# Recommendation kernel: bias and head loads regrouped across the DMA queues, ScalarE's first split moved earlier, and TensorE's last two steps merged bank by bank

A Trainium2 kernel in raw Bass, reviewed for correctness before it was run.

## The reference

~~~python
import numpy as np
import jax
import jax.numpy as jnp
def _softmax(x, axis=-1):
    return jax.nn.softmax(x, axis=axis)
def _gelu(x):
    return jax.nn.gelu(x, approximate=True)
def _silu(x):
    return jax.nn.silu(x)
def _sigmoid(x):
    return jax.nn.sigmoid(x)
def _layernorm(x, axis=-1, eps=1e-5):
    m = jnp.mean(x, axis=axis, keepdims=True)
    v = jnp.var(x, axis=axis, keepdims=True)
    return (x - m) / jnp.sqrt(v + eps)
def _scatter_add(tgt, idx, src, axis=0):
    return tgt.at[idx].add(src)
def _segment_sum(src, seg, n):
    return jax.ops.segment_sum(src, seg, n)
kernel_name = 'mk_rec_standalone_d1_rec_33904f'
def setup_inputs(seed: int = 0):
    np.random.seed(seed)
    _w = jnp.asarray
    def _rec_inputs():
        import jax
        import jax.numpy as jnp
        _rk = jax.random.key(seed)
        r_dense_features = -0.0115869 + 1.00573 * jax.random.normal(jax.random.fold_in(_rk, 1), (1024, 13), jnp.float32)
        r_sparse_features = jnp.stack([jax.random.randint(jax.random.fold_in(jax.random.fold_in(_rk, 2), 0), (1024,), 11, 10000, jnp.int32), jax.random.randint(jax.random.fold_in(jax.random.fold_in(_rk, 2), 1), (1024,), 1, 10000, jnp.int32), jax.random.randint(jax.random.fold_in(jax.random.fold_in(_rk, 2), 2), (1024,), 0, 9999, jnp.int32), jax.random.randint(jax.random.fold_in(jax.random.fold_in(_rk, 2), 3), (1024,), 5, 10000, jnp.int32), jax.random.randint(jax.random.fold_in(jax.random.fold_in(_rk, 2), 4), (1024,), 2, 9999, jnp.int32), jax.random.randint(jax.random.fold_in(jax.random.fold_in(_rk, 2), 5), (1024,), 2, 9998, jnp.int32), jax.random.randint(jax.random.fold_in(jax.random.fold_in(_rk, 2), 6), (1024,), 10, 9994, jnp.int32)], axis=1)
        return r_dense_features, r_sparse_features
    r_dense_features, r_sparse_features = _rec_inputs()
    def _L0_rec_setup():
        import jax, jax.numpy as jnp
        import numpy as np
        B = 2048
        D_DENSE = 13
        F = 7
        CARD = 10000
        E = 64
        D_OUT = 32
        S_OUT = 32
        D_HID = 2 * D_OUT
        S_HID = 2 * S_OUT
        CONCAT = D_OUT + F * S_OUT
        P_IN = CONCAT * CONCAT
        P_HID = 512
        key = jax.random.key(seed)
        ks = jax.random.split(key, 18)
        s = 0.05
        return {'dense_features': jax.random.normal(ks[0], (B, D_DENSE), dtype=jnp.float32), 'sparse_features': jax.random.randint(ks[1], (B, F), 0, CARD, dtype=jnp.int64), 'tokenizers': jnp.arange(CARD, dtype=jnp.int64), 'emb_tables': jax.random.normal(ks[2], (F, CARD, E), dtype=jnp.float32) * s, 'dw1': jax.random.normal(ks[3], (D_DENSE, D_HID), dtype=jnp.float32) * s, 'db1': jnp.zeros((D_HID,), dtype=jnp.float32), 'dw2': jax.random.normal(ks[4], (D_HID, D_OUT), dtype=jnp.float32) * s, 'db2': jnp.zeros((D_OUT,), dtype=jnp.float32), 'sw1': jax.random.normal(ks[5], (F, E, S_HID), dtype=jnp.float32) * s, 'sb1': jnp.zeros((F, S_HID), dtype=jnp.float32), 'sw2': jax.random.normal(ks[6], (F, S_HID, S_OUT), dtype=jnp.float32) * s, 'sb2': jnp.zeros((F, S_OUT), dtype=jnp.float32), 'pw1': jax.random.normal(ks[7], (P_IN, P_HID), dtype=jnp.float32) * s, 'pb1': jnp.zeros((P_HID,), dtype=jnp.float32), 'pw2': jax.random.normal(ks[8], (P_HID, 1), dtype=jnp.float32) * s, 'pb2': jnp.zeros((1,), dtype=jnp.float32)}
    _L0_rec_all = _L0_rec_setup()
    _L0_rec_in = {k: v for k, v in _L0_rec_all.items() if k in ('tokenizers', 'emb_tables', 'dw1', 'db1', 'dw2', 'db2', 'sw1', 'sb1', 'sw2', 'sb2', 'pw1', 'pb1', 'pw2', 'pb2', )}
    del _L0_rec_all
    return {
        "r_dense_features": r_dense_features,
        "r_sparse_features": r_sparse_features,
        "L0_rec_tokenizers": _L0_rec_in["tokenizers"],
        "L0_rec_emb_tables": _L0_rec_in["emb_tables"],
        "L0_rec_dw1": _L0_rec_in["dw1"],
        "L0_rec_db1": _L0_rec_in["db1"],
        "L0_rec_dw2": _L0_rec_in["dw2"],
        "L0_rec_db2": _L0_rec_in["db2"],
        "L0_rec_sw1": _L0_rec_in["sw1"],
        "L0_rec_sb1": _L0_rec_in["sb1"],
        "L0_rec_sw2": _L0_rec_in["sw2"],
        "L0_rec_sb2": _L0_rec_in["sb2"],
        "L0_rec_pw1": _L0_rec_in["pw1"],
        "L0_rec_pb1": _L0_rec_in["pb1"],
        "L0_rec_pw2": _L0_rec_in["pw2"],
        "L0_rec_pb2": _L0_rec_in["pb2"],
    }
def reference(r_dense_features, r_sparse_features, L0_rec_tokenizers, L0_rec_emb_tables, L0_rec_dw1, L0_rec_db1, L0_rec_dw2, L0_rec_db2, L0_rec_sw1, L0_rec_sb1, L0_rec_sw2, L0_rec_sb2, L0_rec_pw1, L0_rec_pb1, L0_rec_pw2, L0_rec_pb2):
    import jax
    import jax.numpy as jnp
    def _L0_rec_ref(dense_features, sparse_features, tokenizers, emb_tables, dw1, db1, dw2, db2, sw1, sb1, sw2, sb2, pw1, pb1, pw2, pb2):
        import jax, jax.numpy as jnp
        import numpy as np
        B = 2048
        D_DENSE = 13
        F = 7
        CARD = 10000
        E = 64
        D_OUT = 32
        S_OUT = 32
        D_HID = 2 * D_OUT
        S_HID = 2 * S_OUT
        CONCAT = D_OUT + F * S_OUT
        P_IN = CONCAT * CONCAT
        P_HID = 512
        dense_out = jnp.maximum(dense_features @ dw1 + db1, 0.0) @ dw2 + db2
        matches = sparse_features[:, :, None] == tokenizers[None, None, :]
        idx = jnp.argmax(matches, axis=2)
        gathered = emb_tables[jnp.arange(emb_tables.shape[0])[None, :], idx]
        h = jnp.maximum(jnp.einsum('bfe,feh->bfh', gathered, sw1) + sb1, 0.0)
        sparse_out = jnp.einsum('bfh,fho->bfo', h, sw2) + sb2
        concat = jnp.concatenate([dense_out, sparse_out.reshape(sparse_out.shape[0], -1)], axis=1)
        outer = jnp.einsum('bi,bj->bij', concat, concat)
        flattened = outer.reshape(concat.shape[0], -1)
        logits = jnp.maximum(flattened @ pw1 + pb1, 0.0) @ pw2 + pb2
        return jax.nn.sigmoid(logits).squeeze()
    y = _L0_rec_ref(r_dense_features, r_sparse_features, L0_rec_tokenizers, L0_rec_emb_tables, L0_rec_dw1, L0_rec_db1, L0_rec_dw2, L0_rec_db2, L0_rec_sw1, L0_rec_sb1, L0_rec_sw2, L0_rec_sb2, L0_rec_pw1, L0_rec_pb1, L0_rec_pw2, L0_rec_pb2)
    return y
_drawn_inputs = setup_inputs
def setup_inputs(seed=0):
    import zlib
    import numpy as np
    out = dict(_drawn_inputs(seed))
    spreads = {'L0_rec_db1': (0.0, 0.8),
     'L0_rec_db2': (0.0, 0.5),
     'L0_rec_sb1': (0.0, 0.8),
     'L0_rec_sb2': (0.0, 0.1),
     'L0_rec_pb1': (0.0, 0.601)}
    factors = {'r_dense_features': 5.045,
     'L0_rec_emb_tables': 8.0,
     'L0_rec_dw1': 5.487,
     'L0_rec_dw2': 5.428,
     'L0_rec_sw1': 8.0,
     'L0_rec_sw2': 2.789,
     'L0_rec_pw2': 3.244}
    for name, (base, spread) in spreads.items():
        noise = np.random.default_rng([zlib.crc32(name.encode()), seed]).standard_normal(out[name].shape)
        drawn = base * np.exp(spread * noise) if base else spread * noise
        out[name] = jnp.asarray(drawn.astype(out[name].dtype))
    for name, factor in factors.items():
        out[name] = (out[name] * factor).astype(out[name].dtype)
    return out
~~~

## The kernel before

This version passed the check below.

~~~python
from contextlib import ExitStack
import concourse.bass as bass
from concourse import mybir
ALU = mybir.AluOpType
ACT = mybir.ActivationFunctionType
AX_X = mybir.AxisListType.X
F32 = mybir.dt.float32
F32R = mybir.dt.float32r
I32 = mybir.dt.int32
U32 = mybir.dt.uint32
P = 128
def rec_kernel(nc, dense, sparse, tokens, emb, dw1, db1, dw2, db2, sw1, sb1, sw2, sb2, pw1, pb1, pw2, pb2, out):
    B, D_DENSE = dense.shape
    F, CARD, E = emb.shape
    S_OUT = sw2.shape[2]
    C = (F + 1) * S_OUT
    N_HID = pw1.shape[1]
    BT = B // P
    HALF = 512
    NH = B // HALF
    NT = N_HID // P
    PAIRS = (F + 1) // 2
    SLOT = E
    assert E == sw1.shape[2] == dw1.shape[1] and 2 * E == P and C == 2 * P and dw2.shape[1] == S_OUT
    assert NT * NH == 8 and BT * P == B
    BLOCK, GROUP = "block", "group"
    N_BLOCKS = C // 64
    ROUNDS = ([((BLOCK, 32), z, 4) for z in range(N_BLOCKS)]
              + [((GROUP, 64), k, 8) for k in range(4)]
              + [((GROUP, 128), k, 16) for k in range(4)])
    TAIL = [((GROUP, m), 0, m // 2) for m in (16, 8, 4, 2)] + [((GROUP, 1), 0, 2)]
    BLOCK_STEPS = 4
    FIRST_64, FIRST_128, FIRST_TAIL = 16, 48, 112
    TAIL_ROUND = len(ROUNDS)
    ROUNDS = ROUNDS + TAIL
    STEPS = sum(n for _, _, n in ROUNDS)
    SQUARES, LAST = STEPS - 2, STEPS - 1
    PARK_AFTER = BLOCK_STEPS
    N_EARLY = 2
    W_RING = 4
    CHUNK = 1000
    N_CHUNKS = CARD // CHUNK
    TOK_P = 80
    Q = BT * F
    assert CARD % CHUNK == 0 and CARD % TOK_P == 0 and STEPS == 129
    with ExitStack() as ctx:
        def sb(name, shape, dt=F32):
            return ctx.enter_context(nc.sbuf_tensor(name, shape, dt))
        def sem(name):
            return ctx.enter_context(nc.semaphore(name))
        c_dram = nc.dram_tensor("features_dram", (C, B), F32, kind="Internal")
        psum = ctx.enter_context(nc.psum_tensor("psum", [P, 8, HALF], F32))
        query = sb("query", [P, BT, F], I32)
        query_hi = sb("query_hi", [P, BT, F], I32)
        query_lo = sb("query_lo", [P, BT, F], I32)
        query_hi_f = sb("query_hi_f", [P, BT, F])
        query_lo_f = sb("query_lo_f", [P, BT, F])
        valid = sb("valid", [P, BT, F])
        found = sb("found", [P, BT, F])
        table_start = sb("table_start", [P, BT, F], I32)
        row = sb("row", [P, BT, F], U32)
        tok = sb("tok", [TOK_P, CARD // TOK_P], I32)
        tok_want = sb("tok_want", [TOK_P, CARD // TOK_P], I32)
        tok_bad = sb("tok_bad", [TOK_P, CARD // TOK_P])
        tok_bad_any = sb("tok_bad_any", [TOK_P, 1])
        ones = sb("ones", [P, 1])
        bad_count = sb("bad_count", [1, 1], I32)
        tok_all = sb("tok_all", [P, CHUNK], I32)
        rank_i = sb("rank_i", [P, CHUNK], I32)
        chunk_best = sb("chunk_best", [P, Q])
        best = sb("best", [P, Q])
        dense_in = sb("dense_in", [P, BT, D_DENSE])
        tower_in = sb("tower_in", [P, BT, F + 1, E])
        ident = sb("ident", [P, P])
        w1 = sb("w1", [P, PAIRS, P])
        w2 = sb("w2", [P, PAIRS, 2 * S_OUT])
        w2_lane = sb("w2_lane", [P, 2, P])
        bias1 = sb("bias1", [P, PAIRS])
        bias2 = sb("bias2", [2 * S_OUT, PAIRS])
        bias_lane = sb("bias_lane", [P, 2])
        tower_in_t = sb("tower_in_t", [P, PAIRS, B])
        hidden = sb("hidden", [P, 4, B])
        tok_hi = hidden[:, 0, 0:CHUNK].bitcast(I32)
        tok_lo = hidden[:, 1, 0:CHUNK].bitcast(I32)
        rank = hidden[:, 2, 0:CHUNK]
        match = hidden[:, 3, 0:CHUNK]
        feat = sb("feat", [P, 2, B])
        staged = sb("staged", [P, 2, B])
        cur = sb("cur", [P, 2, B])
        prod = sb("prod", [P, 2, 2, B])
        x_head = sb("x_head", [P, 2, 2, B], F32R)
        x_tail = sb("x_tail", [P, 2, 2, B], F32R)
        w_ij = sb("w_ij", [P, W_RING, 2, N_HID])
        w_ji = sb("w_ji", [P, W_RING, 2, N_HID])
        w_head = sb("w_head", [P, 2, 2, N_HID], F32R)
        w_tail = sb("w_tail", [P, 2, 2, N_HID], F32R)
        head_b1 = sb("head_b1", [P, NT])
        head_w2 = sb("head_w2", [P, NT])
        head_b2 = sb("head_b2", [1, 1])
        parked = sb("parked", [P, 4, HALF])
        summed = tower_in_t[:, 0:2, :].rearrange("p a (b n) -> p (a b) n", n=HALF)
        score = tower_in_t[:, 2, :].rearrange("p (h n) -> p h n", n=HALF)
        result = sb("result", [1, B])
        sigmoid_warm = sb("sigmoid_warm", [1, 1])
        query_loaded = sem("query_loaded")
        tok_loaded = sem("tok_loaded")
        dense_loaded = sem("dense_loaded")
        w1_loaded = sem("w1_loaded")
        w2_loaded = sem("w2_loaded")
        bias_loaded = sem("bias_loaded")
        head_loaded = sem("head_loaded")
        pool_consts = sem("pool_consts")
        zeroed = sem("zeroed")
        dve_step = sem("dve_step")
        tok_checked = sem("tok_checked")
        bad_summed = sem("bad_summed")
        bad_ready = sem("bad_ready")
        chunk_loaded = sem("chunk_loaded")
        chunk_used = sem("chunk_used")
        gen_step = sem("gen_step")
        rows_ready = sem("rows_ready")
        gathered = [sem(f"gathered_{p}") for p in range(PAIRS)]
        dense_placed = sem("dense_placed")
        ones_ready = sem("ones_ready")
        transposed = sem("transposed")
        in_t_ready = [sem(f"in_t_ready_{h}") for h in range(NH)]
        layer1_done = sem("layer1_done")
        hidden_ready = [sem(f"hidden_ready_{h}") for h in range(NH)]
        layer2_done = sem("layer2_done")
        feat_ready = [sem(f"feat_ready_{h}") for h in range(NH)]
        w2_lane_ready = sem("w2_lane_ready")
        seed_done = sem("seed_done")
        seeded = sem("seeded")
        feat_stored = [sem(f"feat_stored_{p}") for p in range(PAIRS)]
        staged_loaded = sem("staged_loaded")
        staged_free = sem("staged_free")
        lower_spread = sem("lower_spread")
        w_loaded = [sem(f"w_loaded_{s}") for s in range(W_RING)]
        w_summed = sem("w_summed")
        prod_ready = sem("prod_ready")
        w_head_ready = sem("w_head_ready")
        x_head_ready = sem("x_head_ready")
        w_tail_ready = sem("w_tail_ready")
        x_tail_ready = sem("x_tail_ready")
        steps_done = sem("steps_done")
        bank_done = sem("bank_done")
        bank_closed = sem("bank_closed")
        bank_parked = sem("bank_parked")
        bank_summed = sem("bank_summed")
        bank_relu = sem("bank_relu")
        score_step = sem("score_step")
        logits_done = sem("logits_done")
        result_ready = sem("result_ready")
        result_stored = sem("result_stored")
        W_DMAS = 3 * 16
        ST_DMAS = 5 * 16
        def lanes(kind, upper, lower):
            how, m = kind
            if how == BLOCK:
                return [[upper, 32], [8 * lower, 4]]
            by_group = [2 * m * (upper + lower), P // m]
            return [[upper, m], by_group] if m >= 64 else [by_group, [upper, m]]
        def w_step_loads(eng, kind, start, t, slot, tiles=2):
            m = kind[1]
            origin = start * (C + 1)
            for u in range(tiles):
                ij = bass.AP(pw1.tensor, (origin + (t + u) * C + m) * N_HID,
                             [[s * N_HID, n] for s, n in lanes(kind, 1, C)] + [[1, N_HID]])
                eng.dma_start(w_ij[:, slot, u, :], ij).then_inc(w_loaded[slot], 16)
            ji = bass.AP(pw1.tensor, (origin + m * C + t) * N_HID,
                         [[s * N_HID, n] for s, n in lanes(kind, C, 1)] + [[1, tiles * N_HID]])
            eng.dma_start(w_ji[:, slot, 0:tiles, :].rearrange("p u n -> p (u n)"), ji).then_inc(w_loaded[slot], 16)
        def feat_rows(offset, pattern):
            return bass.AP(c_dram, offset * B, [[s * B, n] for s, n in pattern] + [[1, B]])
        def stage_round(eng, kind, k, number):
            how, m = kind
            start = k * 64 if how == BLOCK else 0
            if not (isinstance(number, int) and number == 1):
                eng.wait_ge(staged_free, number - 1)
            eng.dma_start(staged[:, 0, :], feat_rows(start + m, lanes(kind, 1, 0))).then_inc(staged_loaded, 16)
            for q in range(4):
                if how == BLOCK:
                    lower = feat_rows(start, [[1, 32]])
                elif m == 128:
                    lower = feat_rows(k * 32, [[1, 32]])
                elif m == 64:
                    lower = feat_rows(k * 16, [[1, 16], [128, 2]])
                else:
                    lower = feat_rows(64 * q, [[2 * m, 32 // m], [1, m]])
                eng.dma_start(staged[32 * q:32 * q + 32, 1, :], lower).then_inc(staged_loaded, 16)
        def spread_mask(kind, t):
            how, m = kind
            if how == BLOCK:
                return [8 * (lane % 4) + t for lane in range(32)]
            if m == 128:
                return [t] * 32
            if m == 64:
                return [2 * t + lane % 2 for lane in range(32)]
            return [lane // m * m + t for lane in range(32)]
        BIAS_DMAS = 2 * (PAIRS + 1) + 5
        END_ORDER = [4, 5, 6, 7, 0, 1, 2, 3]
        SEED_BANK = 4
        def cols(h):
            return slice(h * HALF, (h + 1) * HALF)
        def block_lanes(p):
            return slice(64 * (p % 2), 64 * (p % 2) + 64)
        def tower_bank(p, h):
            return 2 * p + h
        block = ctx.enter_context(nc.Block())
        @block.sync
        def _(sp):
            sp.dma_start(query[:], sparse.rearrange("(p t) f -> p t f", t=BT)).then_inc(query_loaded, 16)
            sp.dma_start(tok[:], tokens.rearrange("(p n) -> p n", p=TOK_P)).then_inc(tok_loaded, 16)
            sp.dma_start(dense_in[:], dense.rearrange("(p t) d -> p t d", t=BT)).then_inc(dense_loaded, 16)
            sp.wait_ge(zeroed, 2)
            sp.dma_start(w1[0:D_DENSE, 0, 0:SLOT], dw1).then_inc(w1_loaded, 16)
            sp.dma_start(w1[SLOT:P, :, SLOT:P], sw1[0:F:2].rearrange("f e h -> e f h")).then_inc(w1_loaded, 16)
            sp.dma_start(w1[0:SLOT, 1:PAIRS, 0:SLOT], sw1[1:F:2].rearrange("f e h -> e f h")).then_inc(w1_loaded, 16)
            for s in range(F + 1):
                at = SLOT * (s % 2)
                sp.dma_start(w2[at:at + SLOT, s // 2, S_OUT * (s % 2):S_OUT * (s % 2 + 1)],
                             dw2 if s == 0 else sw2[s - 1]).then_inc(w2_loaded, 16)
            for slot in range(BLOCK_STEPS):
                w_step_loads(sp, (BLOCK, 32), 0, 2 * slot, slot)
            for z in range(1, N_BLOCKS):
                for slot in range(BLOCK_STEPS):
                    sp.wait_ge(w_tail_ready, z * BLOCK_STEPS + slot + 1 - W_RING)
                    w_step_loads(sp, (BLOCK, 32), z * 64, 2 * slot, slot)
                    if slot == 0:
                        sp.wait_ge(feat_stored[z], 16)
                        if z == N_BLOCKS - 1:
                            sp.wait_ge(feat_stored[0], 16)
                        stage_round(sp, (BLOCK, 32), z, z)
            for m, n, first, before in ((64, 8, FIRST_64, N_BLOCKS), (128, 16, FIRST_128, N_BLOCKS + 4)):
                with sp.Fori(0, 4) as k:
                    for s in range(n):
                        sp.wait_ge(w_tail_ready, k * n + (first + s + 1 - W_RING))
                        w_step_loads(sp, (GROUP, m), 0, k * (2 * n) + 2 * s, s % W_RING)
                        if s == 0:
                            stage_round(sp, (GROUP, m), k, k + before)
            step = FIRST_TAIL
            for number, (kind, _k, n) in enumerate(TAIL[:-1], TAIL_ROUND):
                for s in range(n):
                    sp.wait_ge(w_tail_ready, step + 1 - W_RING)
                    w_step_loads(sp, kind, 0, 2 * s, step % W_RING)
                    if s == 0:
                        stage_round(sp, kind, 0, number)
                    step += 1
            sp.wait_ge(w_tail_ready, SQUARES + 1 - W_RING)
            for h in range(2):
                jj = bass.AP(pw1.tensor, h * P * (C + 1) * N_HID, [[(C + 1) * N_HID, P], [1, N_HID]])
                sp.dma_start(w_ij[:, SQUARES % W_RING, h, :], jj).then_inc(w_loaded[SQUARES % W_RING], 16)
            sp.wait_ge(w_tail_ready, LAST + 1 - W_RING)
            w_step_loads(sp, (GROUP, 1), 0, 0, LAST % W_RING, tiles=1)
            stage_round(sp, (GROUP, 1), 0, len(ROUNDS) - 1)
            sp.wait_ge(result_ready, NH)
            sp.dma_start(out.rearrange("(a n) -> a n", a=1), result[:]).then_inc(result_stored, 16)
            sp.wait_ge(result_stored, 16)
        @block.gpsimd
        def _(pool):
            nc.gpsimd.iota(tok_want[:], [[1, CARD // TOK_P]], base=0, channel_multiplier=CARD // TOK_P
                           ).then_inc(pool_consts, 1)
            nc.gpsimd.iota(table_start[:], [[0, BT], [CARD, F]], base=0, channel_multiplier=0
                           ).then_inc(pool_consts, 1)
            nc.gpsimd.memset(w1[:], 0.0).then_inc(zeroed, 1)
            nc.gpsimd.memset(w2[:], 0.0).then_inc(zeroed, 1)
            nc.gpsimd.iota(rank_i[:], [[-1, CHUNK]], base=CARD, channel_multiplier=0).then_inc(pool_consts, 1)
            nc.gpsimd.memset(ident[:], 0.0).then_inc(pool_consts, 1)
            pool.wait_ge(pool_consts, 4)
            nc.gpsimd.affine_select(out=ident[:], in_=ident[:], compare_op=ALU.not_equal, fill=1.0, base=0,
                                    pattern=[[-1, P]], channel_multiplier=1).then_inc(pool_consts, 1)
            pool.wait_ge(bad_ready, 1)
            bad = pool.value_load(bad_count[0:1, 0:1], min_val=0, max_val=TOK_P)
            with pool.If(bad > 0):
                with pool.Fori(0, N_CHUNKS) as ch:
                    chunk = bass.AP(tokens.tensor, ch * CHUNK, [[0, P], [1, CHUNK]])
                    pool.dma_start(tok_all[:], chunk).then_inc(chunk_loaded, 16)
                    pool.wait_ge(chunk_used, ch + 1)
            emb_rows = emb.rearrange("f c e -> (f c) e")
            pool.wait_ge(rows_ready, 1)
            for f in range(F):
                for t in range(BT):
                    pool.indirect_dma_start(
                        out=tower_in[:, t, f + 1, :], out_offset=None, in_=emb_rows,
                        in_offset=bass.IndirectOffsetOnAxis(ap=row[:, t, f:f + 1], axis=0),
                    ).then_inc(gathered[(f + 1) // 2], 16)
        @block.scalar
        def _(act):
            act.dma_start(bias1[0:SLOT, 0:1], db1.rearrange("(p a) -> p a", a=1)).then_inc(bias_loaded, 16)
            act.dma_start(bias1[SLOT:P, 0:1], sb1[0:1].rearrange("f h -> h f")).then_inc(bias_loaded, 16)
            for p in range(1, PAIRS):
                act.dma_start(bias1[:, p:p + 1], sb1[2 * p - 1:2 * p + 1].rearrange("f (h a) -> (f h) a", a=1)
                              ).then_inc(bias_loaded, 16)
            act.dma_start(bias2[0:S_OUT, 0:1], db2.rearrange("(p a) -> p a", a=1)).then_inc(bias_loaded, 16)
            act.dma_start(bias2[S_OUT:2 * S_OUT, 0:1], sb2[0:1].rearrange("f h -> h f")).then_inc(bias_loaded, 16)
            for p in range(1, PAIRS):
                act.dma_start(bias2[:, p:p + 1], sb2[2 * p - 1:2 * p + 1].rearrange("f (h a) -> (f h) a", a=1)
                              ).then_inc(bias_loaded, 16)
            act.dma_start(bias_lane[:, 0:1], bass.AP(sb2.tensor, 0, [[1, S_OUT], [0, P // S_OUT], [1, 1]])
                          ).then_inc(bias_loaded, 16)
            for q in range(P // S_OUT):
                act.dma_start(bias_lane[S_OUT * q:S_OUT * (q + 1), 1:2], db2.rearrange("(p a) -> p a", a=1)
                              ).then_inc(bias_loaded, 16)
            with nc.allow_non_contiguous_dma(reason="512 values each"):
                act.dma_start(head_b1[:], pb1.rearrange("(t p) -> p t", p=P)).then_inc(head_loaded, 16)
                act.dma_start(head_w2[:], pw2.rearrange("(t p) a -> p (t a)", p=P)).then_inc(head_loaded, 16)
            act.dma_start(head_b2[:], pb2.rearrange("(p a) -> p a", a=1)).then_inc(head_loaded, 16)
            act.wait_ge(ones_ready, 1)
            nc.scalar.activation(sigmoid_warm[:], ones[0:1, :], ACT.Sigmoid)
            act.wait_ge(bias_loaded, 16 * BIAS_DMAS)
            def tower_pieces(pairs, halves):
                pieces = [(p, h) for p in pairs for h in halves]
                tower_hidden(pieces)
                tower_features(pieces)
            def tower_hidden(pieces):
                for p, h in pieces:
                    act.wait_ge(transposed, NH * p + h + 1)
                    nc.scalar.copy(tower_in_t[:, p, cols(h)], psum[:, tower_bank(p, h), :]).then_inc(in_t_ready[h], 1)
                for p, h in pieces:
                    act.wait_ge(layer1_done, NH * p + h + 1)
                    nc.scalar.activation(hidden[:, p, cols(h)], psum[:, tower_bank(p, h), :], ACT.Relu,
                                         bias=bias1[:, p:p + 1]).then_inc(hidden_ready[h], 1)
            def tower_features(pieces):
                for p, h in pieces:
                    act.wait_ge(layer2_done, NH * p + h + 1)
                    nc.scalar.activation(feat[block_lanes(p), p // 2, cols(h)],
                                         psum[0:2 * S_OUT, tower_bank(p, h), :], ACT.Identity,
                                         bias=bias2[:, p:p + 1]).then_inc(feat_ready[h], 1)
            def store_features(p):
                for h in range(NH):
                    act.wait_ge(feat_ready[h], p + 1)
                act.dma_start(feat_rows(64 * p, [[1, 64]]), feat[block_lanes(p), p // 2, :]
                              ).then_inc(feat_stored[p], 16)
            tower_hidden([(0, 0)])
            for n in range(2):
                act.wait_ge(seed_done, n + 1)
                nc.scalar.activation(cur[:, n, cols(0)], psum[:, SEED_BANK + n, :], ACT.Identity,
                                     bias=bias_lane[:, n:n + 1]).then_inc(seeded, 1)
            tower_features([(0, 0)])
            store_features(0)
            tower_pieces([1], range(NH))
            store_features(1)
            def split_heads(step, parity, slot, weights, count, tiles=2, reused=True):
                if reused:
                    act.wait_ge(steps_done, step - 1)
                act.wait_ge(weights, count)
                nc.scalar.copy(w_head[:, parity, 0:tiles, :], w_ij[:, slot, 0:tiles, :]).then_inc(w_head_ready, 1)
                act.wait_ge(prod_ready, step + 1)
                nc.scalar.copy(x_head[:, parity, 0:tiles, :], prod[:, parity, 0:tiles, :]).then_inc(x_head_ready, 1)
            for step in range(PARK_AFTER + 1):
                split_heads(step, step % 2, step % W_RING, w_summed, step + 1, reused=step >= 2)
            for n in range(4):
                act.wait_ge(bank_closed, n + 1)
                nc.scalar.copy(parked[:, n, :], psum[:, 4 + n, :]).then_inc(bank_parked, 1)
            tower_pieces(range(N_EARLY, PAIRS), range(NH))
            for p in range(N_EARLY, PAIRS):
                store_features(p)
            for step in range(PARK_AFTER + 1, 2 * W_RING):
                split_heads(step, step % 2, step % W_RING, w_summed, step + 1)
            with act.Fori(2, SQUARES // W_RING) as it:
                for slot in range(W_RING):
                    split_heads(it * W_RING + slot, slot % 2, slot, w_summed, it * W_RING + slot + 1)
            for step in range(SQUARES // W_RING * W_RING, SQUARES):
                split_heads(step, step % 2, step % W_RING, w_summed, step + 1)
            split_heads(SQUARES, SQUARES % 2, SQUARES % W_RING, w_loaded[SQUARES % W_RING],
                        SQUARES // W_RING * W_DMAS + 2 * 16)
            split_heads(LAST, LAST % 2, LAST % W_RING, w_summed, LAST, tiles=1)
            act.wait_ge(head_loaded, 48)
            for n, bank in enumerate(END_ORDER):
                if bank >= 4:
                    act.wait_ge(bank_summed, n + 1)
                    ins = nc.scalar.activation(hidden[:, bank // NH, cols(bank % NH)], summed[:, bank - 4, :], ACT.Relu)
                else:
                    act.wait_ge(bank_done, n + 1)
                    ins = nc.scalar.activation(hidden[:, bank // NH, cols(bank % NH)], psum[:, bank, :], ACT.Relu,
                                               bias=head_b1[:, bank // NH:bank // NH + 1])
                ins.then_inc(bank_relu, 1)
            for h in range(NH):
                act.wait_ge(logits_done, h + 1)
                half_tiles = HALF // P
                nc.scalar.activation(
                    result[0:1, :].rearrange("a (p t) -> a t p", t=BT)[:, h * half_tiles:(h + 1) * half_tiles, :],
                    psum[0:1, 4 + h, :].rearrange("a (t p) -> a t p", p=P), ACT.Sigmoid, bias=head_b2[0:1, 0:1]
                ).then_inc(result_ready, 1)
        @block.vector
        def _(dve):
            chain = [0]
            def link(ins):
                chain[0] += 1
                ins.then_inc(dve_step, 1)
                dve.wait_ge(dve_step, chain[0])
            v = nc.vector
            v.memset(ones[:], 1.0).then_inc(ones_ready, 1)
            link(v.memset(tower_in[:, :, 0, :], 0.0))
            dve.wait_ge(tok_loaded, 16)
            dve.wait_ge(pool_consts, 1)
            link(v.tensor_tensor(tok_bad[:], tok[:], tok_want[:], ALU.not_equal))
            v.reduce_max(tok_bad_any[:], tok_bad[:], AX_X).then_inc(tok_checked, 1)
            dve.wait_ge(query_loaded, 16)
            link(v.tensor_scalar(valid[:], query[:], 0.0, None, ALU.is_ge))
            link(v.scalar_tensor_tensor(out=valid[:], in0=query[:], scalar=float(CARD - 1), in1=valid[:],
                                        op0=ALU.is_le, op1=ALU.mult))
            link(v.tensor_tensor(found[:], query[:], valid[:], ALU.mult))
            dve.wait_ge(bad_summed, 1)
            v.tensor_copy(bad_count[:], psum[0:1, 0, 0:1]).then_inc(bad_ready, 1)
            dve.wait_ge(bad_ready, 1)
            bad = dve.value_load(bad_count[0:1, 0:1], min_val=0, max_val=TOK_P)
            with dve.If(bad > 0):
                gen = [0]
                def glink(ins):
                    gen[0] += 1
                    ins.then_inc(gen_step, 1)
                    dve.wait_ge(gen_step, gen[0])
                dve.wait_ge(pool_consts, 3)
                glink(v.tensor_single_scalar(query_hi[:], query[:], 16, ALU.arith_shift_right))
                glink(v.tensor_single_scalar(query_lo[:], query[:], 0xFFFF, ALU.bitwise_and))
                glink(v.tensor_copy(query_hi_f[:], query_hi[:]))
                glink(v.tensor_copy(query_lo_f[:], query_lo[:]))
                glink(v.tensor_copy(rank, rank_i[:]))
                glink(v.memset(best[:], 0.0))
                before, per_chunk = gen[0], 2 + 3 * Q + 2
                hi_f = query_hi_f[:].rearrange("p t f -> p (t f)")
                lo_f = query_lo_f[:].rearrange("p t f -> p (t f)")
                with dve.Fori(0, N_CHUNKS) as ch:
                    inner = [0]
                    def clink(ins):
                        inner[0] += 1
                        ins.then_inc(gen_step, 1)
                        dve.wait_ge(gen_step, ch * per_chunk + (before + inner[0]))
                    dve.wait_ge(chunk_loaded, ch * 16 + 16)
                    clink(v.tensor_single_scalar(tok_hi, tok_all[:], 16, ALU.arith_shift_right))
                    clink(v.tensor_single_scalar(tok_lo, tok_all[:], 0xFFFF, ALU.bitwise_and))
                    for q in range(Q):
                        clink(v.scalar_tensor_tensor(out=match, in0=tok_lo, scalar=lo_f[:, q:q + 1],
                                                     in1=rank, op0=ALU.is_equal, op1=ALU.mult))
                        clink(v.scalar_tensor_tensor(out=match, in0=tok_hi, scalar=hi_f[:, q:q + 1],
                                                     in1=match, op0=ALU.is_equal, op1=ALU.mult))
                        clink(v.reduce_max(chunk_best[:, q:q + 1], match, AX_X))
                    clink(v.tensor_tensor(best[:], best[:], chunk_best[:], ALU.max))
                    clink(v.tensor_scalar(rank, rank, -float(CHUNK), None, ALU.add))
                    assert inner[0] == per_chunk
                    dve.sem_inc(chunk_used, 1)
                end = before + per_chunk * N_CHUNKS
                best3 = best[:].rearrange("p (t f) -> p t f", f=F)
                for n, ins in enumerate((
                    lambda: v.tensor_scalar(valid[:], best3, 0.0, None, ALU.is_gt),
                    lambda: v.tensor_scalar(found[:], best3, -1.0, float(CARD), ALU.mult, ALU.add),
                    lambda: v.tensor_tensor(found[:], found[:], valid[:], ALU.mult),
                )):
                    ins().then_inc(gen_step, 1)
                    dve.wait_ge(gen_step, end + n + 1)
            dve.wait_ge(pool_consts, 2)
            v.tensor_tensor(row[:], found[:], table_start[:], ALU.add).then_inc(rows_ready, 1)
            dve.wait_ge(dense_loaded, 16)
            v.tensor_copy(tower_in[:, :, 0, 0:D_DENSE], dense_in[:]).then_inc(dense_placed, 1)
            dve.wait_ge(w2_loaded, (F + 1) * 16)
            v.tensor_copy(w2_lane[:, 0, :].rearrange("p (r q) -> p r q", r=S_OUT),
                          w2[:, 0, S_OUT:2 * S_OUT].unsqueeze(2).to_broadcast([P, S_OUT, P // S_OUT])
                          ).then_inc(w2_lane_ready, 1)
            v.tensor_copy(w2_lane[:, 1, :].rearrange("p (q r) -> p q r", r=S_OUT),
                          w2[:, 0, 0:S_OUT].unsqueeze(1).to_broadcast([P, P // S_OUT, S_OUT])
                          ).then_inc(w2_lane_ready, 1)
            dve.wait_ge(bias_loaded, 16 * BIAS_DMAS)
            h, bank = 1, tower_bank(0, 1)
            dve.wait_ge(transposed, h + 1)
            v.tensor_copy(tower_in_t[:, 0, cols(h)], psum[:, bank, :]).then_inc(in_t_ready[h], 1)
            dve.wait_ge(layer1_done, h + 1)
            v.tensor_scalar(hidden[:, 0, cols(h)], psum[:, bank, :], bias1[:, 0:1], 0.0, ALU.add, ALU.max
                            ).then_inc(hidden_ready[h], 1)
            for n in range(2):
                dve.wait_ge(seed_done, 2 * h + n + 1)
                v.tensor_scalar(cur[:, n, cols(h)], psum[:, SEED_BANK + 2 * h + n, :], bias_lane[:, n:n + 1], None,
                                ALU.add).then_inc(seeded, 1)
            dve.wait_ge(layer2_done, h + 1)
            v.tensor_scalar(feat[block_lanes(0), 0, cols(h)], psum[0:2 * S_OUT, bank, :], bias2[:, 0:1], None, ALU.add
                            ).then_inc(feat_ready[h], 1)
            def start_round(r):
                dve.wait_ge(staged_loaded, r * ST_DMAS)
                v.tensor_copy(cur[:].rearrange("p a n -> p (a n)"), staged[:].rearrange("p a n -> p (a n)")
                              ).then_inc(staged_free, 1)
                dve.wait_ge(staged_free, r)
            def sum_weights(slot, use):
                flat = "p u n -> p (u n)"
                dve.wait_ge(w_loaded[slot], use * W_DMAS + W_DMAS)
                v.tensor_tensor(w_ij[:, slot].rearrange(flat), w_ij[:, slot].rearrange(flat),
                                w_ji[:, slot].rearrange(flat), ALU.add).then_inc(w_summed, 1)
            def spread_lower(kind, t, parity):
                for u in range(2):
                    ins = v.stream_shuffle(prod[:, parity, u, :], cur[:, 1, :], spread_mask(kind, t + u))
                ins.then_inc(lower_spread, 1)
            def multiply(step, parity):
                dve.wait_ge(lower_spread, step + 1)
                v.tensor_tensor(prod[:, parity], prod[:, parity],
                                cur[:, 0:1, :].to_broadcast([P, 2, B]), ALU.mult).then_inc(prod_ready, 1)
            def weight_tails(step, parity, slot, tiles=2):
                dve.wait_ge(w_head_ready, step + 1)
                v.tensor_tensor(w_tail[:, parity, 0:tiles, :], w_ij[:, slot, 0:tiles, :],
                                w_head[:, parity, 0:tiles, :].bitcast(F32), ALU.subtract).then_inc(w_tail_ready, 1)
            def product_tails(step, parity, tiles=2):
                dve.wait_ge(x_head_ready, step + 1)
                v.tensor_tensor(x_tail[:, parity, 0:tiles, :], prod[:, parity, 0:tiles, :],
                                x_head[:, parity, 0:tiles, :].bitcast(F32), ALU.subtract).then_inc(x_tail_ready, 1)
            def round_steps(kind, n, r, number, first):
                for s in range(n):
                    step = r * n + (first + s)
                    if s == 0:
                        if number is None:
                            dve.wait_ge(seeded, 2 * NH)
                        else:
                            start_round(number)
                    sum_weights(s % W_RING, r * (n // W_RING) + (first + s) // W_RING)
                    if s:
                        if s >= 2:
                            dve.wait_ge(x_tail_ready, r * n + (first + s - 1))
                        weight_tails(r * n + (first + s - 1), (s - 1) % 2, (s - 1) % W_RING)
                    spread_lower(kind, 2 * s, s % 2)
                    if s:
                        product_tails(r * n + (first + s - 1), (s - 1) % 2)
                    multiply(step, s % 2)
                weight_tails(r * n + (first + n - 1), 1, W_RING - 1)
                product_tails(r * n + (first + n - 1), 1)
                dve.wait_ge(prod_ready, r * n + (first + n))
                dve.wait_ge(x_tail_ready, r * n + (first + n))
            def looped_rounds(kind, n_rounds, n, first_round, first):
                with dve.Fori(0, n_rounds) as r:
                    round_steps(kind, n, r, r + first_round, first)
            round_steps((BLOCK, 32), BLOCK_STEPS, 0, None, 0)
            looped_rounds((BLOCK, 32), N_BLOCKS - 1, BLOCK_STEPS, 1, BLOCK_STEPS)
            looped_rounds((GROUP, 64), 4, 8, N_BLOCKS, FIRST_64)
            looped_rounds((GROUP, 128), 4, 16, N_BLOCKS + 4, FIRST_128)
            step = FIRST_TAIL
            for number, (kind, _k, n) in enumerate(TAIL[:-1], TAIL_ROUND):
                dve.wait_ge(prod_ready, step)
                start_round(number)
                for s in range(n):
                    sum_weights(step % W_RING, step // W_RING)
                    if step > FIRST_TAIL:
                        weight_tails(step - 1, (step - 1) % 2, (step - 1) % W_RING)
                    dve.wait_ge(x_tail_ready, step - 1)
                    spread_lower(kind, 2 * s, step % 2)
                    if step > FIRST_TAIL:
                        product_tails(step - 1, (step - 1) % 2)
                    multiply(step, step % 2)
                    step += 1
            dve.wait_ge(x_tail_ready, SQUARES - 1)
            v.tensor_tensor(prod[:, SQUARES % 2], feat[:], feat[:], ALU.mult).then_inc(prod_ready, 1)
            weight_tails(SQUARES - 1, (SQUARES - 1) % 2, (SQUARES - 1) % W_RING)
            product_tails(SQUARES - 1, (SQUARES - 1) % 2)
            dve.wait_ge(prod_ready, LAST)
            start_round(len(ROUNDS) - 1)
            dve.wait_ge(w_loaded[LAST % W_RING], LAST // W_RING * W_DMAS + 2 * 16)
            v.tensor_tensor(w_ij[:, LAST % W_RING, 0, :], w_ij[:, LAST % W_RING, 0, :],
                            w_ji[:, LAST % W_RING, 0, :], ALU.add).then_inc(w_summed, 1)
            dve.wait_ge(x_tail_ready, LAST - 1)
            v.tensor_tensor(prod[:, LAST % 2, 0, :], cur[:, 0, :], cur[:, 1, :], ALU.mult).then_inc(prod_ready, 1)
            weight_tails(SQUARES, SQUARES % 2, SQUARES % W_RING)
            product_tails(SQUARES, SQUARES % 2)
            weight_tails(LAST, LAST % 2, LAST % W_RING, tiles=1)
            product_tails(LAST, LAST % 2, tiles=1)
            dve.wait_ge(head_loaded, 48)
            for n in range(4):
                dve.wait_ge(bank_done, n + 1)
                nt = (4 + n) // NH
                v.scalar_tensor_tensor(out=summed[:, n, :], in0=psum[:, 4 + n, :], scalar=head_b1[:, nt:nt + 1],
                                       in1=parked[:, n, :], op0=ALU.add, op1=ALU.add).then_inc(bank_summed, 1)
            for n, bank in enumerate(END_ORDER):
                nt, h = bank // NH, bank % NH
                dve.wait_ge(bank_relu, n + 1)
                if n < NH:
                    ins = v.tensor_scalar(score[:, h, :], hidden[:, nt, cols(h)], head_w2[:, nt:nt + 1], None, ALU.mult)
                else:
                    dve.wait_ge(score_step, n - 1)
                    ins = v.scalar_tensor_tensor(out=score[:, h, :], in0=hidden[:, nt, cols(h)],
                                                 scalar=head_w2[:, nt:nt + 1], in1=score[:, h, :],
                                                 op0=ALU.mult, op1=ALU.add)
                ins.then_inc(score_step, 1)
        @block.tensor
        def _(pe):
            pe.wait_ge(tok_checked, 1)
            pe.matmul(psum[0:1, 0, 0:1], tok_bad_any[:], ones[0:TOK_P, :], start=True, stop=True
                      ).then_inc(bad_summed, 1)
            pe.wait_ge(pool_consts, 5)
            pe.wait_ge(bad_ready, 1)
            pe.wait_ge(dense_placed, 1)
            pe.wait_ge(w1_loaded, 3 * 16)
            pe.wait_ge(w2_loaded, (F + 1) * 16)
            pe.wait_ge(w2_lane_ready, 2)
            def towers(pairs):
                pieces = [(p, h) for p in pairs for h in range(NH)]
                for p, h in pieces:
                    if h == 0:
                        pe.wait_ge(gathered[p], (1 if p == 0 else 2) * BT * 16)
                    if p >= N_EARLY:
                        pe.wait_ge(bank_parked, tower_bank(p, h) - 3)
                    for t in range(BT // NH):
                        slots = tower_in[:, h * BT // NH + t, 2 * p:2 * p + 2, :].rearrange("p s e -> p (s e)")
                        ins = pe.transpose(psum[:, tower_bank(p, h), t * P:(t + 1) * P], slots, ident[:])
                    ins.then_inc(transposed, 1)
                for p, h in pieces:
                    pe.wait_ge(in_t_ready[h], p + 1)
                    pe.matmul(psum[:, tower_bank(p, h), :], w1[:, p, :], tower_in_t[:, p, cols(h)],
                              start=True, stop=True).then_inc(layer1_done, 1)
                for p, h in pieces:
                    pe.wait_ge(hidden_ready[h], p + 1)
                    if p == 0:
                        for n in range(2):
                            pe.matmul(psum[:, SEED_BANK + 2 * h + n, :], w2_lane[:, n, :], hidden[:, 0, cols(h)],
                                      start=True, stop=True).then_inc(seed_done, 1)
                for p, h in pieces:
                    pe.matmul(psum[0:2 * S_OUT, tower_bank(p, h), :], w2[:, p, :], hidden[:, p, cols(h)],
                              start=True, stop=True).then_inc(layer2_done, 1)
            TERMS = ((w_head, x_head), (w_tail, x_head), (w_head, x_tail))
            def product(bank, term, parity, u, start=False, stop=False):
                nt, h = bank // NH, bank % NH
                w, x = TERMS[term]
                return pe.matmul(psum[:, bank, :], w[:, parity, u, nt * P:(nt + 1) * P], x[:, parity, u, cols(h)],
                                 start=start, stop=stop)
            def step_products(step, parity, fresh=()):
                pe.wait_ge(w_head_ready, step + 1)
                pe.wait_ge(x_head_ready, step + 1)
                for u in range(2):
                    for bank in range(8):
                        product(bank, 0, parity, u, start=bank in fresh and u == 0)
                pe.wait_ge(w_tail_ready, step + 1)
                for u in range(2):
                    for bank in range(8):
                        product(bank, 1, parity, u)
                pe.wait_ge(x_tail_ready, step + 1)
                for u in range(2):
                    for bank in range(8):
                        ins = product(bank, 2, parity, u)
                ins.then_inc(steps_done, 1)
            for p in range(N_EARLY):
                towers([p])
            for h in range(NH):
                pe.wait_ge(feat_ready[h], N_EARLY)
            pe.wait_ge(seeded, 2 * NH)
            step_products(0, 0, fresh=range(8))
            for step in range(1, PARK_AFTER - 1):
                step_products(step, step % 2)
            step, parity = PARK_AFTER - 1, (PARK_AFTER - 1) % 2
            pe.wait_ge(w_tail_ready, step + 1)
            pe.wait_ge(x_tail_ready, step + 1)
            for bank in END_ORDER:
                for term in range(3):
                    for u in range(2):
                        ins = product(bank, term, parity, u, stop=bank >= 4 and term == 2 and u == 1)
                if bank >= 4:
                    ins.then_inc(bank_closed, 1)
            ins.then_inc(steps_done, 1)
            towers(range(N_EARLY, PAIRS))
            for h in range(NH):
                pe.wait_ge(feat_ready[h], PAIRS)
            step_products(PARK_AFTER, PARK_AFTER % 2, fresh=range(4, 8))
            step_products(PARK_AFTER + 1, (PARK_AFTER + 1) % 2)
            with pe.Fori(PARK_AFTER // 2 + 1, LAST // 2) as it:
                for parity in range(2):
                    step_products(it * 2 + parity, parity)
            pe.wait_ge(w_tail_ready, LAST + 1)
            pe.wait_ge(x_tail_ready, LAST + 1)
            for bank in END_ORDER:
                for term in range(3):
                    ins = product(bank, term, LAST % 2, 0, stop=term == 2)
                ins.then_inc(bank_done, 1)
            for h in range(NH):
                pe.wait_ge(score_step, 2 * NT - NH + h + 1)
                pe.matmul(psum[0:1, 4 + h, :], ones[:], score[:, h, :], start=True, stop=True).then_inc(logits_done, 1)
_INS = ["r_dense_features", "r_sparse_features", "L0_rec_tokenizers", "L0_rec_emb_tables", "L0_rec_dw1",
        "L0_rec_db1", "L0_rec_dw2", "L0_rec_db2", "L0_rec_sw1", "L0_rec_sb1", "L0_rec_sw2", "L0_rec_sb2",
        "L0_rec_pw1", "L0_rec_pb1", "L0_rec_pw2", "L0_rec_pb2"]
def kernel(**inputs):
    import numpy as np
    import concourse.bacc as bacc
    from concourse.bass_utils import run_bass_kernel_spmd
    nc = bacc.Bacc("TRN2", target_bir_lowering=False, num_devices=1)
    arrays, args = {}, []
    for name in _INS:
        a = np.ascontiguousarray(inputs[name])
        arrays[f"in_{name}"] = a
        args.append(nc.dram_tensor(f"in_{name}", a.shape, mybir.dt.from_np(a.dtype), kind="ExternalInput").ap())
    out = nc.dram_tensor("out_probability", (arrays["in_r_dense_features"].shape[0],), F32, kind="ExternalOutput").ap()
    rec_kernel(nc, *args, out)
    r = run_bass_kernel_spmd(nc, [arrays], core_ids=[0])
    return r.results[0]["out_probability"]
~~~

## The change

The change shortens the start and the end of the kernel. The small bias loads shrink from fifteen DMAs to eight, and the three head loads move from ScalarE's queue to Sync. ScalarE splits the first step's operands between the two halves of the second tower's work, so VectorE can start its tails sooner. At the end, TensorE runs half of the squares step for all banks while the last operands are prepared, then finishes each bank with the remaining squares and the last step, so that bank-by-bank evacuation overlaps more matmuls.

~~~diff
--- before.py
+++ after.py
@@ -196,9 +196,9 @@
                 return [t] * 32
             if m == 64:
                 return [2 * t + lane % 2 for lane in range(32)]
             return [lane // m * m + t for lane in range(32)]
-        BIAS_DMAS = 2 * (PAIRS + 1) + 5
+        BIAS_DMAS = 8
         END_ORDER = [4, 5, 6, 7, 0, 1, 2, 3]
         SEED_BANK = 4
         def cols(h):
             return slice(h * HALF, (h + 1) * HALF)
@@ -221,8 +221,12 @@
                 sp.dma_start(w2[at:at + SLOT, s // 2, S_OUT * (s % 2):S_OUT * (s % 2 + 1)],
                              dw2 if s == 0 else sw2[s - 1]).then_inc(w2_loaded, 16)
             for slot in range(BLOCK_STEPS):
                 w_step_loads(sp, (BLOCK, 32), 0, 2 * slot, slot)
+            with nc.allow_non_contiguous_dma(reason="512 values each"):
+                sp.dma_start(head_b1[:], pb1.rearrange("(t p) -> p t", p=P)).then_inc(head_loaded, 16)
+                sp.dma_start(head_w2[:], pw2.rearrange("(t p) a -> p (t a)", p=P)).then_inc(head_loaded, 16)
+            sp.dma_start(head_b2[:], pb2.rearrange("(p a) -> p a", a=1)).then_inc(head_loaded, 16)
             for z in range(1, N_BLOCKS):
                 for slot in range(BLOCK_STEPS):
                     sp.wait_ge(w_tail_ready, z * BLOCK_STEPS + slot + 1 - W_RING)
                     w_step_loads(sp, (BLOCK, 32), z * 64, 2 * slot, slot)
@@ -285,29 +289,23 @@
                         in_offset=bass.IndirectOffsetOnAxis(ap=row[:, t, f:f + 1], axis=0),
                     ).then_inc(gathered[(f + 1) // 2], 16)
         @block.scalar
         def _(act):
-            act.dma_start(bias1[0:SLOT, 0:1], db1.rearrange("(p a) -> p a", a=1)).then_inc(bias_loaded, 16)
-            act.dma_start(bias1[SLOT:P, 0:1], sb1[0:1].rearrange("f h -> h f")).then_inc(bias_loaded, 16)
-            for p in range(1, PAIRS):
-                act.dma_start(bias1[:, p:p + 1], sb1[2 * p - 1:2 * p + 1].rearrange("f (h a) -> (f h) a", a=1)
-                              ).then_inc(bias_loaded, 16)
-            act.dma_start(bias2[0:S_OUT, 0:1], db2.rearrange("(p a) -> p a", a=1)).then_inc(bias_loaded, 16)
-            act.dma_start(bias2[S_OUT:2 * S_OUT, 0:1], sb2[0:1].rearrange("f h -> h f")).then_inc(bias_loaded, 16)
-            for p in range(1, PAIRS):
-                act.dma_start(bias2[:, p:p + 1], sb2[2 * p - 1:2 * p + 1].rearrange("f (h a) -> (f h) a", a=1)
-                              ).then_inc(bias_loaded, 16)
-            act.dma_start(bias_lane[:, 0:1], bass.AP(sb2.tensor, 0, [[1, S_OUT], [0, P // S_OUT], [1, 1]])
-                          ).then_inc(bias_loaded, 16)
-            for q in range(P // S_OUT):
-                act.dma_start(bias_lane[S_OUT * q:S_OUT * (q + 1), 1:2], db2.rearrange("(p a) -> p a", a=1)
-                              ).then_inc(bias_loaded, 16)
-            with nc.allow_non_contiguous_dma(reason="512 values each"):
-                act.dma_start(head_b1[:], pb1.rearrange("(t p) -> p t", p=P)).then_inc(head_loaded, 16)
-                act.dma_start(head_w2[:], pw2.rearrange("(t p) a -> p (t a)", p=P)).then_inc(head_loaded, 16)
-            act.dma_start(head_b2[:], pb2.rearrange("(p a) -> p a", a=1)).then_inc(head_loaded, 16)
             act.wait_ge(ones_ready, 1)
             nc.scalar.activation(sigmoid_warm[:], ones[0:1, :], ACT.Sigmoid)
+            with nc.allow_non_contiguous_dma(reason="a few hundred values"):
+                act.dma_start(bias1[0:SLOT, 0:1], db1.rearrange("(p a) -> p a", a=1)).then_inc(bias_loaded, 16)
+                act.dma_start(bias1[SLOT:P, 0:1], sb1[0:1].rearrange("f h -> h f")).then_inc(bias_loaded, 16)
+                act.dma_start(bias1[:, 1:PAIRS], bass.AP(sb1.tensor, SLOT, [[1, P], [P, PAIRS - 1]])
+                              ).then_inc(bias_loaded, 16)
+                act.dma_start(bias2[0:S_OUT, 0:1], db2.rearrange("(p a) -> p a", a=1)).then_inc(bias_loaded, 16)
+                act.dma_start(bias2[S_OUT:2 * S_OUT, 0:1], sb2[0:1].rearrange("f h -> h f")).then_inc(bias_loaded, 16)
+                act.dma_start(bias2[:, 1:PAIRS], bass.AP(sb2.tensor, S_OUT, [[1, 2 * S_OUT], [2 * S_OUT, PAIRS - 1]])
+                              ).then_inc(bias_loaded, 16)
+                act.dma_start(bias_lane[:, 0:1], bass.AP(sb2.tensor, 0, [[1, S_OUT], [0, P // S_OUT], [1, 1]])
+                              ).then_inc(bias_loaded, 16)
+                act.dma_start(bias_lane[:, 1:2], bass.AP(db2.tensor, 0, [[0, P // S_OUT], [1, S_OUT], [1, 1]])
+                              ).then_inc(bias_loaded, 16)
             act.wait_ge(bias_loaded, 16 * BIAS_DMAS)
             def tower_pieces(pairs, halves):
                 pieces = [(p, h) for p in pairs for h in halves]
                 tower_hidden(pieces)
@@ -337,18 +335,21 @@
                 nc.scalar.activation(cur[:, n, cols(0)], psum[:, SEED_BANK + n, :], ACT.Identity,
                                      bias=bias_lane[:, n:n + 1]).then_inc(seeded, 1)
             tower_features([(0, 0)])
             store_features(0)
-            tower_pieces([1], range(NH))
-            store_features(1)
             def split_heads(step, parity, slot, weights, count, tiles=2, reused=True):
                 if reused:
                     act.wait_ge(steps_done, step - 1)
                 act.wait_ge(weights, count)
                 nc.scalar.copy(w_head[:, parity, 0:tiles, :], w_ij[:, slot, 0:tiles, :]).then_inc(w_head_ready, 1)
                 act.wait_ge(prod_ready, step + 1)
                 nc.scalar.copy(x_head[:, parity, 0:tiles, :], prod[:, parity, 0:tiles, :]).then_inc(x_head_ready, 1)
-            for step in range(PARK_AFTER + 1):
+            second = [(1, h) for h in range(NH)]
+            tower_hidden(second)
+            split_heads(0, 0, 0, w_summed, 1, reused=False)
+            tower_features(second)
+            store_features(1)
+            for step in range(1, PARK_AFTER + 1):
                 split_heads(step, step % 2, step % W_RING, w_summed, step + 1, reused=step >= 2)
             for n in range(4):
                 act.wait_ge(bank_closed, n + 1)
                 nc.scalar.copy(parked[:, n, :], psum[:, 4 + n, :]).then_inc(bank_parked, 1)
@@ -652,16 +653,23 @@
             for h in range(NH):
                 pe.wait_ge(feat_ready[h], PAIRS)
             step_products(PARK_AFTER, PARK_AFTER % 2, fresh=range(4, 8))
             step_products(PARK_AFTER + 1, (PARK_AFTER + 1) % 2)
-            with pe.Fori(PARK_AFTER // 2 + 1, LAST // 2) as it:
+            with pe.Fori(PARK_AFTER // 2 + 1, SQUARES // 2) as it:
                 for parity in range(2):
                     step_products(it * 2 + parity, parity)
+            step_products(SQUARES - 1, (SQUARES - 1) % 2)
+            pe.wait_ge(w_tail_ready, SQUARES + 1)
+            pe.wait_ge(x_tail_ready, SQUARES + 1)
+            for bank in END_ORDER:
+                for term in range(3):
+                    product(bank, term, SQUARES % 2, 0)
             pe.wait_ge(w_tail_ready, LAST + 1)
             pe.wait_ge(x_tail_ready, LAST + 1)
             for bank in END_ORDER:
-                for term in range(3):
-                    ins = product(bank, term, LAST % 2, 0, stop=term == 2)
+                for parity, u in ((SQUARES % 2, 1), (LAST % 2, 0)):
+                    for term in range(3):
+                        ins = product(bank, term, parity, u, stop=parity == LAST % 2 and term == 2)
                 ins.then_inc(bank_done, 1)
             for h in range(NH):
                 pe.wait_ge(score_step, 2 * NT - NH + h + 1)
                 pe.matmul(psum[0:1, 4 + h, :], ones[:], score[:, h, :], start=True, stop=True).then_inc(logits_done, 1)
~~~

## The check

The check is the build for the chip, then a run in the instruction-level simulator with its race detector on. The run must end, and the outputs must be finite and agree with the reference within bounds. The ways it can end:

A. it passes
B. a data race: two accesses to the same memory (SBUF, PSUM or DRAM) that nothing orders, a PSUM bank conflict among them
C. a semaphore race: a wait that different increments can meet, or an increment or clear that is not ordered with a wait and can change what the wait sees
D. deadlock or hang: instructions wait on each other for ever, whether the build finds the cycle, the simulator stops, or the run times out
E. NaN or inf turns up in an output or on the way
F. wrong values: finite, but they differ from the reference by more than the check allows
G. a read of memory that was never written or still holds another tile's data, or an access out of bounds
H. the build refuses the kernel: no space, an operand or instruction that the hardware rules do not allow, or a check of the builder such as low-precision accumulation
I. the chip stops the program with an error

## The review, before the run

Sizes: B=1024, NH=2, NT=4, PAIRS=4, PARK_AFTER=4, W_RING=4, SQUARES=127, LAST=128.

**TensorE tail and `steps_done` (least trusted).** The squares step no longer increments `steps_done`.
- Increments come from step 0, steps 1 and 2, the parking step 3, steps 4 and 5, the loop over `it` 3..62 (steps 6..125), and the static `step_products(SQUARES - 1, ...)` for 126. The total is 1+2+1+2+120+1 = 127.
- The largest wait is in `split_heads(LAST, ...)`: `act.wait_ge(steps_done, step - 1)` = 127. It is met exactly, with no hang.
- That count also protects the right buffer. LAST writes parity 0, whose previous reader is step 126. SQUARES uses parity 1 and nothing overwrites it afterwards, so reading its `u=1` late is safe.
- VectorE's parity 0 tails follow `w_head_ready` and `x_head_ready` at 129, which come after that ScalarE wait.

**Coverage of products.** SQUARES runs `u=0` in the first END_ORDER loop and `u=1` in the second, three terms each. LAST runs `(0, 0)` only, matching `tiles=1`. `stop` falls only on LAST's third term, just before `bank_done`. No `start` is set, so the sums carry on.

**Waits for squares.** `w_tail_ready` and `x_tail_ready` at 128 mean step 127's tails are written. VectorE waited for both heads at 128 before writing them, so the dropped explicit head waits are covered transitively, as they already were for LAST.

**Cycle check at the tail.** VectorE issues step 127's tails after LAST's product. These need LAST's weights and staged rows (Sync waits for `w_tail_ready` 125) and `w_head_ready` 128 (ScalarE waits for `steps_done` 126). None of them needs TensorE's step 127.

**ScalarE's early split.**
- `split_heads(0, ..., reused=False)` waits for `w_summed` 1 and `prod_ready` 1.
- VectorE reaches these after `seeded` 4, which needs `towers([0])` and the earlier seeds of ScalarE and VectorE, plus Sync's weights. Nothing there needs `tower_features(second)`.
- TensorE's layer 2 for pair 1 needs only `hidden_ready`, which `tower_hidden(second)` has already given.
- VectorE then stalls at most at `w_head_ready` 2 until ScalarE reaches step 1.

**PSUM banks 2 and 3.** ScalarE reads them in `tower_features(second)`, now after the split. TensorE's step 0 overwrites them only after `pe.wait_ge(feat_ready[h], N_EARLY)`, so it is ordered. The split touches no PSUM.

**`feat` and storage.** Sync stages round 1 only after `feat_stored[1]`, and `store_features(1)` still follows both features. VectorE's read of `feat` comes at step 127, long after `w_head_ready` 2.

**`feat_ready` mixing.** `feat_ready[1]` 1 can be met only by VectorE's pair 0, because ScalarE's own increments come after that wait. This is unchanged.

**Bias loads.** There are 3+3+2 = 8 DMAs, matching `BIAS_DMAS = 8` for both waiters.
- `bias1[:, 1:PAIRS]` reads 64 + p + 128k, up to 447, the last of 7·64. Column k+1 is rows 2k+1 and 2k+2, as before.
- `bias2` reads 32 + p + 64k, up to 223, the last of 7·32.
- `bias_lane[:, 1:2]` uses `[[0, 4], [1, 32], [1, 1]]`, so lane 32q+r gets `db2[r]`, as before.
- The strided last dims sit inside `allow_non_contiguous_dma`, the same form as `head_b1`. A source of split shape against 128 partitions was already used for column 0. The leading step of 0 on this queue is new; a DMA source may repeat elements.

**Head loads.** Three DMAs on Sync give 48, outside any loop. Both waits of 48 stand.

**ScalarE start.** `ones_ready` is VectorE's first instruction, so putting the wait before the DMAs cannot block.

**Numerics.** Only the fp32 accumulation order of the last two steps changes.

A 92%, B 2%, C 1%, D 2%, E 0.5%, F 1%, G 0.5%, H 1%, I 0%.

Forecast: A

## The result

The version passed the check.

## Which parts matter

Each of these was run through the same check:

- the change without its part at lines 225 to 225 (from `for z in range(1, N_BLOCKS):`) of the kernel before: deadlocked ("DeadlockException: Deadlock detected! / simulate(): machine quiescent with 13 timeline(s) still parked — deadlock: /   core 0 I-1055: parked on SemWait { wait: SyncWait { sync_type: semaphore, id: 160, ant_name: Some("result_ready"), wait_mode: sem_ge_imm, wait_value: Some(2), wait_reg: None }, receive_overhead_ns: 0 }")
- the change without its part at lines 289 to 310 (from `act.dma_start(bias1[0:SLOT, 0:1], db1.rearrange("(p a) -> p a", a=1)).`) of the kernel before: failed with a semaphore race ("SemaphoreRace: DVE (I-2245) waits for semaphore $105 bias_loaded >= 128, which can be met by Activation (I-1272) (incremented it to 16), Activation (I-1273) (incremented it to 32), Activation (I-1274) (incremented it to 48), Activation (I-1275) (incremented it to 64), Activation (I-1276) (incremented it to 80), Activation (I-1277) (incremented it to 96), Activation (I-1278) (incremented it to 112), Activation (I-1279) (incremented it to 128) and also by Activation (I-1279) (incremented it to 128), Activation (I-1280) (incremented it to 144), Activation (")
- the change without its part at lines 656 to 663 (from `with pe.Fori(PARK_AFTER // 2 + 1, LAST // 2) as it:`) of the kernel before: passed the check

## Why

The new counts and the new order agree everywhere. Two of the three runs with a part left out show which counts must move together.

**Bias loads.** `BIAS_DMAS = 8` must equal the DMAs issued: three into `bias1`, three into `bias2`, two into `bias_lane`, so 128. ScalarE and VectorE both wait for `16 * BIAS_DMAS`, so only all eight can meet it.
- The run that kept the old fifteen loads with the new constant failed: `DVE (I-2245) waits for semaphore $105 bias_loaded >= 128`, met at I-1279 while I-1280 goes on to 144.
- In the old order the first eight are five into `bias1` and three into `bias2`. Two `bias2` columns and all of `bias_lane` come after those eight, and DMAs need not complete in issue order, so a count of 128 would vouch for no particular load.
- That run also kept the three head loads on ScalarE beside Sync's, so `head_loaded` would get 96 in all; the message shown is about `bias_loaded`.

**Head loads.** ScalarE and VectorE each reach `wait_ge(head_loaded, 48)` after their LAST operands. The three DMAs now sit on Sync, before the `z` loop.
- The run without Sync's copies left `head_loaded` with no increment. In code order, Sync's last wait before it stores the output is `sp.wait_ge(result_ready, NH)`. ScalarE, which would raise `result_ready`, is held earlier, at `head_loaded`, and so is VectorE.
- Sync therefore waits on ScalarE, and ScalarE and VectorE wait on loads that nobody issues. The tool names the `result_ready` wait and 13 parked timelines; the rest follows from the code.
- Placed inside the `z` loop, the loads would have run three times, past 48, and made that wait ambiguous. Not run.

**TensorE's tail.** `steps_done` now gets 127 increments: six for steps 0 to 5, 120 from the loop (`it` 3 to 62), one for step 126. `split_heads(LAST, ...)` waits for `step - 1` = 127.
- Without the static `step_products(SQUARES - 1, ...)` the count would stop at 126 and ScalarE would hang. Not run.
- The 127th increment also frees parity 0, which LAST reuses. Squares uses parity 1, and no later step writes it, so its `u=1` products may come late.
- Each product runs once: `u=0` in the first bank loop, `u=1` in the second, and LAST only with `u=0`. `stop` is set only on LAST's third term.
- The run with the old tail passed too. The new tail is not needed for correctness, and both orders keep the values within bounds.

**ScalarE's early split.** `split_heads(0, ...)` needs `w_summed` 1 and `prod_ready` 1. VectorE gives both after `seeded` 4, which needs pair 0's tower and seeds: ScalarE's half of these is earlier on ScalarE, and VectorE's half is earlier on VectorE. TensorE's layer 2 for pair 1 needs `hidden_ready`, already given by `tower_hidden(second)`.
- Banks 2 and 3 are read by `tower_features(second)` after the split. TensorE reaches step 0 only after `pe.wait_ge(feat_ready[h], N_EARLY)`, so it cannot overwrite them early.
- `store_features(1)` still follows both features, and Sync waits for `feat_stored[z]` before staging round 1.

**Index patterns.** `bias1` reads 64 + p + 128k, at most 447 of 448. `bias2` reads 32 + p + 64k, at most 223 of 224. The `[[0, 4], [1, 32], [1, 1]]` pattern repeats `db2` by quarter, as the four old loads did.

Not settled: no run leaves out the early split or the regrouped bias patterns with a matching count. No timing is shown, so whether the change is faster is unknown.

## On a chip

No chip run is shown, so speed and on-chip numerics stay open. By the Trainium skill's DMA page, a leading zero-step dimension of 4 confines a transfer to at most 4 engines, which would apply to the merged `bias_lane[:, 1:2]` load and would cost time rather than correctness.

## The review in hindsight

The forecast was right. The deciding step was counting `steps_done` on TensorE, "The total is 1+2+1+2+120+1 = 127", and setting it against the largest wait, 127. It then showed that the same count frees the parity that LAST reuses, so the number closes both the hang and the overwrite.

The short checks on "3+3+2 = 8 DMAs" and "Three DMAs on Sync give 48" turned out to matter most in the runs: leaving out the part with the first gave a semaphore race, and leaving out the part with the second gave a deadlock. The place it trusted least, the tail, passed in the old form as well as the new. Ranking it first was reasonable, because its waits meet the count exactly, and every line of the argument there holds in the code. No real flaw.

## What to carry to other kernels

When DMAs are merged or moved between queues, recount the increments against every wait on that semaphore: too many increments gave a semaphore race here, and none gave a deadlock. For a wait that stands for several DMAs, check that its value equals the sum of every increment that nothing orders after the counted ones and that can reach the semaphore before the waiter has passed, because a smaller value can be met by different sets of completions. In a deadlock report, the wait the tool names may be only the last in the chain, so follow it back to a semaphore that nobody raises or to a cycle of waits.
